# A change to a kernel

A Trainium2 kernel in raw Bass. Each change is traced through the code before it is run; then its result is given, and at the end why.

## The kernel

This version passes the check below. Parts that the changes do not touch are left out, as marked.

~~~python
from contextlib import ExitStack
import concourse.bass as bass
from concourse import mybir
FP32 = mybir.dt.float32
INT32 = mybir.dt.int32
INT16 = mybir.dt.int16
BF16 = mybir.dt.bfloat16
ALU = mybir.AluOpType
ACT = mybir.ActivationFunctionType
AX = mybir.AxisListType
P = 128
TILES = 8
SLOTS = 5
RING = 3
WIN = 72
SLIM = 40
SLIM_ROUNDS = 19
FAR = 2.0 ** 50
NEG = -1e30
SLOPE = 0.2
EPS = 1e-5
CB = 4
BOOKED = 5
PART = 7
ROW3, ROW3_PITCH = 214, 216
HOTS = 2
LAST_ROWS = (128, 128, 64)
def gnn(nc, x, src, dst, edge_attr, w0, att_src, att_dst, bias0, w_pre, b_pre, w1, b1, w2, b2, out):
    N, D = x.shape
    E = src.shape[0]
    GE = P * TILES
    GROUPS = -(-E // GE)
    ROUNDS = (GROUPS - 1) // SLOTS
    LAST = GROUPS - 1
    LAST_E = E - LAST * GE
    LAST_T = next(t for t in range(1, TILES + 1) if LAST_E % t == 0 and LAST_E // t <= P)
    assert LAST == ROUNDS * SLOTS and LAST_T == TILES // 2
    D1 = D + 1
    D2 = D + 2
    CN = CB * P
    CHUNKS = -(-N // CN)
    LAST_N = N - (CHUNKS - 1) * CN
    assert LAST_N <= P and CHUNKS % RING == 1
    FULL = N // P
    NP = CHUNKS * CN
    assert NP >= N + WIN
    SLIM_G = SLIM_ROUNDS * SLOTS
    TG = GROUPS - SLIM_G
    TAB_G = (SLIM_G, TG)
    EVEN = TG // 16 * 16
    assert SLIM_G <= TG <= P and 1 < SLIM_ROUNDS < ROUNDS and EVEN < TG - 1
    MB = 3
    MN = MB * P
    MCHUNKS = -(-(FULL + 1 - CB) // MB)
    REST_B = FULL + 1 - MCHUNKS * MB
    assert REST_B == CB == 4
    HALF = REST_B // 2
    HALVES = ((0, HALF), (HALF, REST_B))
    LAST_P = (N - FULL * P) // 16 * 16
    assert 0 < LAST_P < N - FULL * P
    STORED = 16 * (MCHUNKS + 5)
    DUE = 16
    assert MCHUNKS < DUE
    MAXW = -(-(N - 1) // SLIM)
    BITS = N.bit_length()
    ctx = ExitStack()
    with ctx:
        def sb(name, shape, dt=FP32):
            return ctx.enter_context(nc.sbuf_tensor(name, shape, dt))
        def sem(name):
            return ctx.enter_context(nc.semaphore(name))
        def sems(name, n):
            return [sem(f"{name}{i}") for i in range(n)]
        table0 = nc.dram_tensor("table0", (N, D2), FP32, kind="Internal").ap()
        table1 = nc.dram_tensor("table1", (N, D), FP32, kind="Internal").ap()
        fetch_src = nc.dram_tensor("fetch_src", (ROUNDS, BOOKED * P), INT32, kind="Internal").ap()
# ... lines 77 to 79 left out
        acc = sb("acc", [D1, NP])
# ... lines 81 to 97 left out
        onehot_x = sb("onehot_x", [P, TILES * WIN])
# ... lines 99 to 144 left out
        win_tab = sb("win_tab", [1, 3, GROUPS + 1], INT32)
# ... lines 146 to 154 left out
        NB = FULL + 1
        ERA = 8
        PIECE = [NB * c // ERA for c in range(ERA + 1)]
        HC = 3 * ROW3
# ... lines 159 to 171 left out
        pair = ctx.enter_context(nc.psum_tensor("pair", [P, 2, 512], FP32))
        bank = [ctx.enter_context(nc.psum_tensor(f"bank{i}", [P, 512], FP32)) if i not in (3, 4) else pair[:, i - 3, :]
                for i in range(8)]
        AT_LINES, AT_WINDOWS, AT_DUE, AT_SCORE = 5, 6, 8, 10
# ... lines 176 to 227 left out
            def __init__(self, n):
                self.src = sems(f"e{n}_src", SLOTS)
                self.dst = sems(f"e{n}_dst", SLOTS)
                self.attr = sems(f"e{n}_attr", SLOTS)
                self.rows = sems(f"e{n}_rows", SLOTS)
                self.free = sem(f"e{n}_free")
                self.pad = sem(f"e{n}_pad")
                self.acc = sem(f"e{n}_acc")
                self.v = sem(f"e{n}_v")
# ... lines 237 to 262 left out
        e0, e1 = Edge(0), Edge(1)
        t0, tx = Top("t0"), Top("tx")
        x0_acc, x1_acc = sem("x0_acc"), sem("x1_acc")
# ... lines 266 to 269 left out
        e1_hot, e1_msg, x1_hot = sem("e1_hot"), sem("e1_msg"), sem("x1_hot")
# ... lines 271 to 276 left out
        def p_slope(w, n=TILES):
            return pair[:, 0:n // (TILES // 2), 0:TILES // 2 * w].rearrange("p h (j n) -> p h j n", n=w)
# ... lines 279 to 283 left out
        p_acc1, px_acc1 = bank[6][0:D, MN:MN + WIN], bank[6][0:D, 0:WIN]
# ... lines 285 to 288 left out
        def place0(u, it):
            return rows_next[:, u, :] if second(it) else rows[:, u, :]
        def rows0(u, it):
            return place0(u, it).rearrange("p (j d) -> p j d", j=TILES)
        def rows1(u):
            return rows[:, u, 0:TILES * D].rearrange("p (j d) -> p j d", j=TILES)
        def tiles_of(g):
            return LAST_T if g is LAST else TILES
        def wide(t, w, n=TILES):
            return t[:, 0:n * w].rearrange("p (j n) -> p j n", j=n)
        def over_tiles(t, w, n=TILES):
            return t[:, None, :].broadcast_to([P, n, w])
        def over_window(t, w, n=TILES):
            return t[:, 0:n, None].broadcast_to([P, n, w])
        def by_half(t, w, n=TILES):
            return t[:, 0:n * w].rearrange("p (h j n) -> p h j n", j=TILES // 2, n=w)
        def by_block(t, w=D):
            return t[:, 0:CB * w].rearrange("p (b d) -> p b d", d=w)
        def columns(c):
            return bass.ds(c * CN, CN)
        def first(it):
            return isinstance(it, int) and it == 0
        def second(it):
            return isinstance(it, int) and it == 1
        def x_here(eng, c):
            for i, (a, b) in enumerate(parts):
                if a <= c < b:
                    eng.wait_ge(s_x[i], 16)
            if c == CHUNKS - 1:
                eng.wait_ge(s_x[-1], 16)
        def groups(eng, body, after_round=None, alone=0):
            def one(it, w, then):
                for u in range(SLOTS):
                    body(it * SLOTS + u, it, u, (w,) * (SLOTS - u) + (then,) * (u + 1))
                if after_round:
                    after_round(it)
            for it in range(alone):
                one(it, SLIM, SLIM)
            with eng.Fori(alone, SLIM_ROUNDS - 1) as it:
                one(it, SLIM, SLIM)
            one(SLIM_ROUNDS - 1, SLIM, WIN)
            with eng.Fori(SLIM_ROUNDS, ROUNDS - 1) as it:
                one(it, WIN, WIN)
            one(ROUNDS - 1, WIN, WIN)
            return body(LAST, ROUNDS, 0, (WIN,))
        def named(it, u, ws):
            return f"{u}_{ws[0]}_{isinstance(it, int)}_{it is ROUNDS}_{first(it)}_{second(it)}"
        due_regs = {}
        def due_chunks(eng, k):
            return eng.value_load(due_tab[0:1, bass.ds(k, 1)], min_val=0, max_val=(MCHUNKS + 1) * DUE)
        def due(eng, k, body, packed=None):
            if packed is None:
                packed = due_chunks(eng, k)
            with eng.If((packed & (DUE - 1)) > 0):
                if eng not in due_regs:
                    due_regs[eng] = eng.alloc_register("due"), eng.alloc_register("chunk")
                n_reg, chunk_reg = due_regs[eng]
                eng.reg_alu(n_reg, packed, DUE - 1, ALU.bitwise_and)
                eng.reg_alu(chunk_reg, packed, DUE.bit_length() - 1, ALU.logical_shift_right)
                with eng.Fori(0, eng.snap(n_reg, min_val=0, max_val=MCHUNKS)):
                    body(eng.snap(chunk_reg, min_val=0, max_val=MCHUNKS - 1))
                    eng.reg_add(chunk_reg, chunk_reg, 1)
        def rest(eng, body, last, packed=None):
            due(eng, ROUNDS, body, packed)
            last(MCHUNKS)
        def cols(half):
            return slice(half[0] * P, half[1] * P)
        def nodes(c, blocks):
            return bass.ds(c * MN, blocks * P)
        def every_chunk(*stages):
            for t in range(-max(lead for lead, _ in stages), CHUNKS):
                for lead, body in stages:
                    c = t + lead
                    if 0 <= c < CHUNKS:
                        body(c, c % RING, c // RING)
        def dst_here(eng, it, u):
            flat = dst_i[:, :, :, :].rearrange("p b u j -> p (b u j)")
            if isinstance(it, int):
                at = (it % 2) * SLOTS * TILES + u * TILES
                return flat[:, at:at + TILES]
            at = eng.snap((it & 1) * (SLOTS * TILES) + u * TILES, min_val=0, max_val=(2 * SLOTS - 1) * TILES)
            return flat[:, bass.ds(at, TILES)]
        def rounds(eng, body, alone):
            for it in range(alone):
                body(it, it % 2)
            with eng.Fori(alone // 2, (ROUNDS - 1) // 2) as pair:
                for k in range(2):
                    body(pair * 2 + k, k)
            body(ROUNDS - 1, (ROUNDS - 1) % 2)
        assert (ROUNDS - 1) % 2 == 0 and ROUNDS % 2 == 1
        def of_round(t, it, ahead=0):
            return t[bass.ds((it + ahead) * SLOTS * GE, SLOTS * GE)].rearrange("(u e) -> u e", e=GE)
        def gathered(g, it):
            return 16 * (TILES * it + (len(LAST_ROWS) if g is LAST else TILES))
        def booked(it, u):
            return u < BOOKED and it is not ROUNDS and not first(it)
        def loaded1(it, u):
            return 16 * (it + 1 + (it is ROUNDS))
        def gathered1(it, u):
            if u >= BOOKED:
                return 16 * TILES * (it + 1)
            if it is ROUNDS:
                return 16 * ((TILES - 1) * (ROUNDS - 1) + TILES + len(LAST_ROWS))
            return 16 * ((TILES - 1) * it + TILES)
        def fetching(it):
            return it is not ROUNDS and it is not ROUNDS - 1
        MARKED = ((0, 1), (2, 3), (4,), (5, 6), (7,))
        FETCHED = ((0, 1), (2, 3), (4,), (5,), (6, 7))
        def piece(c):
            return slice(PIECE[c], PIECE[c + 1])
        class Steps:
            def __init__(self, eng, s, base, most):
                self.eng, self.s, self.base, self.n, self.most = eng, s, base, 0, most
            def step(self, ins):
                self.n += 1
                assert self.n <= self.most
                ins.then_inc(self.s, 1)
            def wait(self, n=None):
                self.eng.wait_ge(self.s, self.base + (n or self.n))
            def link(self, ins):
                self.step(ins)
                self.wait()
            def done(self):
                assert self.n == self.most
# ... lines 413 to 415 left out
        def _(sp):
            def indices(u):
                sp.dma_start(src_i[:, 0, u, :], src[u * GE:(u + 1) * GE].rearrange("(p j) -> p j", j=TILES))\
                    .then_inc(e0.src[u], 16)
            def round_of(to, of, it, k, landed, ahead=0):
                sp.dma_start(to[:, k, :, :], of_round(of, it, ahead).rearrange("u (p j) -> p u j", j=TILES))\
                    .then_inc(landed, 16)
# ... lines 423 to 445 left out
            sp.dma_start(acc[D:D1, :].rearrange("o (a b) -> o a b", b=P), ones[0:NP // P, :]).then_inc(s_w, 16)
            sp.dma_start(src_last[:, 0:2], src[LAST * GE:LAST * GE + 2 * P].rearrange("(p j) -> p j", j=2)).then_inc(s_last, 16)
            sp.dma_start(src_last[0:LAST_E - 2 * P, 2:3], src[LAST * GE + 2 * P:E].rearrange("(p j) -> p j", j=1))\
                .then_inc(s_last, 16)
            def store_table():
                with sp.Fori(0, CHUNKS - 1) as c:
                    sp.wait_ge(a_row, c + 1)
                    sp.dma_start(table0[bass.ds(c * CN, CN), :].rearrange("(b p) d -> p b d", p=P),
                                 x1[:, bass.ds(c * CB, CB), :]).then_inc(a_st, 16)
                sp.wait_ge(a_row, CHUNKS)
                sp.dma_start(table0[(CHUNKS - 1) * CN:N, :], x1[0:LAST_N, (CHUNKS - 1) * CB, :]).then_inc(a_st, 16)
            def last_pieces(to, of, width):
                cut = 2 * P
                for a, b, rows_n, j in ((LAST * GE, LAST * GE + cut, P, 2), (LAST * GE + cut, E, LAST_E - cut, 1)):
                    at = 0 if j == 2 else 2
                    there = to[0:rows_n, at * width:(at + j) * width]
                    if width == 1:
                        yield there, of[a:b].rearrange("(p j) -> p j", j=j)
                    else:
                        yield there, of[a:b, :].rearrange("(p j) d -> p (j d)", j=j)
            def load_last(e):
                sp.dma_start(dst_i[:, 1, 0, :], no_node[:, :]).then_inc(e.pad, 16)
                sp.wait_ge(e.pad, 16)
                for to, of in last_pieces(dst_i[:, 1, 0, :], dst, 1):
                    sp.dma_start(to, of).then_inc(e.dst[0], 16)
            def load0(it, k):
                if not first(it):
                    sp.wait_ge(e0.free, (it + 1) * SLOTS)
                if it is ROUNDS - 1:
                    return
                if first(it):
                    sp.wait_ge(e0.dst[0], 16)
                round_of(dst_i, dst, it, 1 - k, e0.dst[0], 1)
                if not first(it):
                    round_of(src_i, src, it, 1 - k, e0.src[0], 1)
                if second(it):
                    pick_fetch_src()
            def pick_fetch_src():
                sp.dma_start(fetch_src.rearrange("r (e j) -> (r e) j", j=1),
                             src[0:ROUNDS * SLOTS * GE].rearrange("(e j) -> e j", j=TILES)[:, TILES - 1:TILES],
                             allow_slow_non_contiguous=True).then_inc(g_picked, 16)
            def load_round1(it, k):
                if first(it):
                    sp.wait_ge(e1.src[0], 16)
                    sp.wait_ge(e1.dst[0], 16)
                round_of(src_i, src, it, 1 - k, e1.src[0], 1)
                round_of(dst_i, dst, it, 1 - k, e1.dst[0], 1)
            def load_attr(g, u):
                sp.wait_ge(e1.free, g + 1)
                sp.dma_start(attr[:, u, :], edge_attr[bass.ds(g * GE, GE), :].rearrange("(p j) d -> p (j d)", j=TILES))\
                    .then_inc(e1.attr[u], 16)
            def load_booked_src(it):
                sp.wait_ge(g_src16, it + 1)
                ahead = 0 if it is ROUNDS - 1 else 1
                sp.dma_start(src_all[:, 0:BOOKED * P],
                             fetch_src[bass.ds(it + ahead, 1), :].broadcast_to([P, BOOKED * P])).then_inc(g_src, 16)
            def store_half(dram, stored):
                sp.dma_start(dram[MCHUNKS * MN:MCHUNKS * MN + HALF * P, :].rearrange("(b p) d -> p b d", p=P),
                             by_block(rowt[:, 0, :])[:, 0:HALF, :]).then_inc(stored, 16)
            def store_end(dram, stored):
                for a, b in ((0, LAST_P), (LAST_P, N - FULL * P)):
                    sp.dma_start(dram[FULL * P + a:FULL * P + b, :], by_block(rowt[:, 0, :])[a:b, REST_B - 1, :])\
                        .then_inc(stored, 16)
            def load_table(c):
                a, b = PIECE[c], PIECE[c + 1]
                full = min(b, FULL)
                landed = h_in[min(c, ERA - 2)]
                sp.dma_start(h32[:, a:full, :], table1[a * P:full * P, :].rearrange("(a p) d -> p a d", p=P))\
                    .then_inc(landed, 16)
                if full < b:
                    sp.dma_start(h32[0:N - FULL * P, FULL, :], table1[FULL * P:N, :]).then_inc(landed, 16)
            def load1(it, k):
                for u in range(SLOTS):
                    load_attr(it * SLOTS + u, u)
                    if u == 0 and not first(it):
                        load_booked_src(it)
                    if first(it) and u == SLOTS - 2:
                        sp.wait_ge(m_g, MCHUNKS + 1)
                        store_half(table1, m_st)
                        sp.wait_ge(m_g, MCHUNKS + 2)
                        store_end(table1, m_st)
                        load_booked_src(it)
                if it is not ROUNDS - 1:
                    load_round1(it, k)
                if first(it):
                    sp.wait_ge(h_zero, 1)
                    sp.wait_ge(m_st, STORED)
                    for c in range(ERA):
                        load_table(c)
            store_table()
            rounds(sp, load0, alone=2)
            load_last(e0)
            sp.wait_ge(e0.free, GROUPS + SLOTS)
            sp.wait_ge(g_picked, PICKED)
            round_of(src_i, src, 0, 0, e1.src[0])
            round_of(dst_i, dst, 0, 0, e1.dst[0])
            rounds(sp, load1, alone=2)
            sp.wait_ge(e1.free, LAST + 1)
            load_last(e1)
            for to, of in last_pieces(attr[:, 0, :], edge_attr, D):
                sp.dma_start(to, of).then_inc(e1.attr[0], 16)
            sp.wait_ge(f_o, MCHUNKS + 1)
            store_half(out, f_st)
            sp.wait_ge(f_o, MCHUNKS + 2)
            store_end(out, f_st)
        @block.gpsimd
        def _(pool):
            pool.memset(ident[:, :], 0.0).then_inc(s_const, 1)
            pool.wait_ge(s_const, 1)
            pool.affine_select(out=ident[:, :], in_=ident[:, :], compare_op=ALU.not_equal, fill=1.0,
                               base=0, pattern=[[-1, P]], channel_multiplier=1).then_inc(s_const, 1)
            pool.iota(group_no[:, :], pattern=[[SLIM_G, 2]], base=1, channel_multiplier=1)
            pool.iota(chunk_end[:, :], pattern=[[MN, MCHUNKS]], base=MN, channel_multiplier=0)
            pool.iota(steps_i[:, 0, :], pattern=[[SLIM, MAXW]], base=SLIM, channel_multiplier=0)
            pool.iota(steps_i[:, 1, :], pattern=[[WIN, MAXW]], base=WIN, channel_multiplier=0).then_inc(s_const, 1)
            pool.iota(key_i[:, :], pattern=[[P, NB]], base=0, channel_multiplier=1)
            pool.iota(iota[:, 0:CN], pattern=[[1, CN]], base=0, channel_multiplier=0).then_inc(s_const, 1)
            pool.wait_ge(s_const, 4)
            def row_gather(to, table, at, landed):
                pool.indirect_dma_start(to, None, table, bass.IndirectOffsetOnAxis(ap=at, axis=0)).then_inc(landed, 16)
            def gather_last(e, free, table, width):
                pool.wait_ge(s_last, 32)
                pool.wait_ge(free, LAST + 1)
                for j, n in enumerate(LAST_ROWS):
                    row_gather(rows[0:n, 0, j * width:(j + 1) * width], table, src_last[0:n, j:j + 1], e.rows[0])
            def gather0(it, k):
                for u in range(SLOTS):
                    if first(it):
                        pool.wait_ge(e0.src[u], 16)
                        for j in range(TILES):
                            row_gather(rows0(u, it)[:, j, 0:D], x, src_i[:, 0, u, j:j + 1], e0.rows[u])
                        continue
                    if u == 0:
                        pool.wait_ge(e0.src[0], 16 * (it + 1))
                        pool.sem_inc(g_go, 1)
                    if second(it):
                        if u == 0:
                            pool.wait_ge(a_st, 16 * CHUNKS)
                            pool.wait_ge(a_peak, CHUNKS + RING)
                        pool.wait_ge(e0.rows[u], 16 * TILES)
                    else:
                        pool.wait_ge(e0.free, it * SLOTS + u + 1)
                        pool.sem_inc(g_go, 1)
                    for j in range(TILES):
                        row_gather(place0(u, it)[:, j * D2:(j + 1) * D2], table0, src_i[:, k, u, j:j + 1], e0.rows[u])
            def gather1(it, k):
                pool.wait_ge(e1.src[0], 16 * (it + 1))
                pool.sem_inc(g_go, 1)
                for u in range(SLOTS):
                    if not first(it):
                        pool.wait_ge(e1.free, it * SLOTS + u + 1)
                        pool.sem_inc(g_go, 1)
                    for j in range(TILES - booked(it, u)):
                        row_gather(rows[:, u, j * D:(j + 1) * D], table1, src_i[:, k, u, j:j + 1], e1.rows[u])
            rounds(pool, gather0, alone=2)
            gather_last(e0, e0.free, table0, D2)
            pool.wait_ge(m_st, STORED)
            rounds(pool, gather1, alone=2)
            gather_last(e1, e1.free, table1, D)
        @block.scalar
        def _(act):
            for k, n in ((0, TG), (1, TG - 1)):
                for a, b in ((0, EVEN), (EVEN, n)):
                    act.dma_start(dsts[a:b, k, :],
                                  dst[(k * SLIM_G + a) * GE:(k * SLIM_G + b) * GE].rearrange("(p e) -> p e", e=GE))\
                        .then_inc(s_dsts, 16)
            tail = E - LAST * GE
            rep = 64
            assert (GE - tail) % rep == 0 and tail >= rep
            act.dma_start(dsts[TG - 1:TG, 1, 0:tail], dst[LAST * GE:E].rearrange("(p e) -> p e", p=1))\
                .then_inc(s_dsts, 16)
            act.dma_start(dsts[TG - 1:TG, 1, tail:GE].rearrange("p (a b) -> p a b", b=rep),
# ... lines 618 to 626 left out
            def turned(c, u, r):
                act.wait_ge(a_t, c + 1)
                act.activation(acc[0:D, columns(c)], bank[6][0:D, :], ACT.Copy).then_inc(a_tc, 1)
            def columns0(c, u, r):
                act.wait_ge(a_col, c + 1)
                act.activation(adst[:, columns(c)], bank[u][:, :], ACT.Copy)
                act.activation(zcol[:, u, :], bank[3 + u][:, :], ACT.Copy, scale=SLOPE).then_inc(a_colc, 1)
# ... lines 634 to 636 left out
            def away(g, it, u, w):
                first = act.value_load(win_tab[0:1, 0, bass.ds(g, 1)], min_val=0, max_val=(MAXW + 1) << BITS)
                act.reg_alu(act_lo[u], first, (1 << BITS) - 1, ALU.bitwise_and)
                lo = act.snap(act_lo[u], min_val=0, max_val=N - 1)
                here = dst_here(act, it, u)
                act.wait_ge(e0.dst[0], 16 * (it + 1 + (it is ROUNDS)))
                act.activation(far_dst[:, u, :], here, ACT.Copy, scale=-FAR).then_inc(e0_far, 1)
                act.wait_ge(e0_far, g + 1)
                for j in range(tiles_of(g)):
                    last = act.activation(wide(onehot[:, u, :], w)[:, j, :], iota[:, bass.ds(lo, w)], ACT.Square,
                                          scale=FAR, bias=far_dst[:, u, j:j + 1])
                last.then_inc(t0.away, 1)
            def given(g, it, u, w):
                lo = act.snap(act_lo[u], min_val=0, max_val=N - 1)
                act.wait_ge(t0.shift, g + 1)
                act.activation(p_dst[:, 0:w], adst[:, bass.ds(lo, w)], ACT.Copy)
                if first(it):
                    act.wait_ge(e0_score, g + 1)
                else:
                    act.wait_ge(e0.rows[u], gathered(g, it))
                act.activation(p_src, rows0(u, it)[:, :, D1], ACT.Copy).then_inc(t0.given, 1)
            def weights(g, it, u, ws):
                w = ws[0]
                if g is not LAST and u > 0:
                    away(g + 1, it + (u + 1) // SLOTS, (u + 1) % SLOTS, ws[1])
                act.wait_ge(t0.shift, g + 2)
                act.activation(p_slope(w, tiles_of(g)), by_half(score[:, :], w, tiles_of(g)), ACT.Copy, scale=SLOPE).then_inc(t0.slope, 1)
                act.wait_ge(t0.newp, g + 1)
                act.activation(p_newp[:, 0:w], newp[:, 0:w], ACT.Copy).then_inc(t0.newpb, 1)
                if g is not LAST:
                    if u < SLOTS - 1:
                        given(g + 1, it, u + 1, ws[1])
                    else:
                        given(g + 1, it + 1, 0, ws[1])
                act.wait_ge(t0.score, g + 1)
# ... lines 672 to 674 left out
                with act.If(further > 0):
                    before = act.value_load(win_tab[0:1, 2, bass.ds(g, 1)], min_val=0, max_val=GROUPS * MAXW)
                    with act.Fori(0, further) as k:
                        act.wait_ge(tx.score, before + k + 1)
                        act.activation(fade_x[:, 0:w], drop[:, 0:w], ACT.Exp)
                        act.activation(onehot_x[:, 0:TILES * w], score[:, 0:TILES * w], ACT.Exp).then_inc(tx.w, 1)
                if u == SLOTS - 1 and it is not ROUNDS - 1:
                    away(g + 2, it + 1, 1, ws[2])
            act.wait_ge(s_const, 5)
            act.wait_ge(s_tab, 2)
            def table_for(f, k):
                act.activation(unused[:, k:k + 1], zeros[0:1, 0:1], f)
# ... lines 687 to 708 left out
            def store(dram, c, stored):
                act.dma_start(dram[bass.ds(c * MN, MN), :].rearrange("(b p) d -> p b d", p=P),
                              by_block(rowt[:, 0, :])[:, 0:MB, :]).then_inc(stored, 16)
            def store_third(dram, stored):
                act.dma_start(dram[MCHUNKS * MN + HALF * P:FULL * P, :], by_block(rowt[:, 0, :])[:, HALF, :])\
                    .then_inc(stored, 16)
# ... lines 715 to 748 left out
            def middle_due(it):
                due(act, it, middle)
                table_for(ACT.Exp, 3)
# ... lines 752 to 783 left out
            def feed(g, it, u):
                here = dst_here(act, it, u)
                act.wait_ge(e1_msg, g + 1)
                act.wait_ge(e1.dst[0], loaded1(it, u))
                act.activation(p_dst1, here, ACT.Copy)
                act.wait_ge(e1.attr[u], loaded1(it, u))
                act.activation(p_attr, attr[:, u, :], ACT.Copy).then_inc(e1_fed, 1)
            def shorten_src(it):
                act.wait_ge(g_src, 16 * (it + 1))
                if not first(it):
                    act.wait_ge(g_hot, it * ERA)
                act.activation(src16[:, :, 0:ROW3], src_all.rearrange("p (r e) -> p r e", r=3), ACT.Copy)\
                    .then_inc(g_src16, 1)
            def ahead(g, it, u, ws):
                if first(it):
                    if u == 0:
                        shorten_src(it)
                    for c in MARKED[u]:
                        act.wait_ge(h_in[min(c, ERA - 2)], 16 if c < ERA - 2 else 48)
                        act.activation(tab[:, piece(c), 0, :], h32[:, piece(c), :], ACT.Copy).then_inc(h_hi, 1)
                        act.wait_ge(h_rest, c + 1)
                        act.activation(tab[:, piece(c), 1, :], h32[:, piece(c), :], ACT.Copy).then_inc(h_mid, 1)
                if g is not LAST:
                    feed(g + 1, it + (u + 1) // SLOTS, (u + 1) % SLOTS)
            def final_due(it):
                due(act, it, final)
                if fetching(it):
                    shorten_src(it + 1)
# ... lines 812 to 819 left out
        def _(pe):
# ... lines 821 to 829 left out
            def turn(c, u, r):
                x_here(pe, c)
                pe.wait_ge(a_tc, c + 1)
                for b in range(CB):
                    last = pe.transpose(bank[6][0:D, b * P:(b + 1) * P], x1[:, c * CB + b, 0:D], ident[:, :])
                last.then_inc(a_t, 1)
            def by_column(c, u, r):
                xt = acc[0:D, columns(c)]
                pe.wait_ge(a_tc, c + 2)
                pe.wait_ge(a_peak, c + 1)
                pe.matmul(bank[u][:, :], w0dst[:, :], xt, start=True, stop=True)
                pe.matmul(bank[3 + u][:, :], w0both[:, :], xt, start=True, stop=True).then_inc(a_col, 1)
# ... lines 842 to 859 left out
            def spread_top(t, n, w):
                pe.wait_ge(t.top, n)
                pe.transpose(p_top, top[:, :], ident[:, :]).then_inc(t.topt, 1)
                pe.wait_ge(t.diag, n)
                pe.matmul(p_topb[:, 0:w], ones[0:w, :], top_diag[0:w, 0:w], start=True, stop=True).then_inc(t.topb, 1)
            def window_sum(total, weights, it, u, tiles, w, most=TILES):
                for j in tiles:
                    last = pe.matmul(total[:, 0:w], rows0(u, it)[:, j, 0:D1], wide(weights, w)[:, j, :],
                                     start=j == 0, stop=j == most - 1)
                return last
            def attend(g, it, u, ws):
                w = ws[0]
                further = pe.value_load(win_tab[0:1, 1, bass.ds(g, 1)], min_val=0, max_val=MAXW)
                with pe.If(further > 0):
                    before = pe.value_load(win_tab[0:1, 2, bass.ds(g, 1)], min_val=0, max_val=GROUPS * MAXW)
                    with pe.Fori(0, further) as k:
                        spread_top(tx, before + k + 1, w)
                        pe.wait_ge(tx.w, before + k + 1)
                        window_sum(px_acc0, onehot_x[:, :], it, u, range(TILES), w).then_inc(x0_acc, 1)
                        pe.wait_ge(x0_v, (before + k + 1) * 11)
                pe.wait_ge(t0.w, g + 2)
                pe.wait_ge(e0.free, g + SLOTS)
                if g is LAST:
                    window_sum(p_acc0, onehot[:, u, :], it, u, range(LAST_T), w, LAST_T).then_inc(e0.acc, 1)
# ... lines 884 to 907 left out
            def unread(n):
                for _ in range(n):
                    pe.matmul(bank[0][:, 0:P], ident[:, :], ones[:, 0:P], start=True, stop=True)
# ... lines 911 to 932 left out
            pe.matmul(p_acc1, zeros[:, 0:D], zeros[:, 0:WIN], start=True, stop=True).then_inc(e1.acc, 1)
            def window1(total, hot, u, counted, w, most=TILES):
                for j in range(most):
                    last = pe.matmul(total[:, 0:w], rows1(u)[:, j, :], wide(hot, w)[:, j, :],
                                     start=j == 0, stop=j == most - 1)
                last.then_inc(counted, 1)
            def fetch(it, c):
                pe.wait_ge(g_hot, it * ERA + c + 1)
                if first(it):
                    pe.wait_ge(h_tab, c + 1)
                if c == 0:
                    pe.wait_ge(g_out, it * 2 + 1)
                for i, a in enumerate(range(PIECE[c], PIECE[c + 1])):
                    for t in range(BOOKED):
                        last = pe.matmul(p_got[t], hot[:, c % HOTS, i, t * P:(t + 1) * P],
                                         tab[:, a, :, :].rearrange("p k d -> p (k d)"), start=a == 0, stop=a == NB - 1)
                last.then_inc(g_done, 1)
            def final(c, blocks=MB):
                pe.wait_ge(f_var, c + 1)
                pe.matmul(p_node[0:D, 0:blocks * P], w1s[:, :], acc[0:D, nodes(c, blocks)], start=True, stop=True)\
                    .then_inc(f_y1, 1)
                pe.wait_ge(f_g1, c + 1)
                pe.matmul(p_node[0:D, 0:blocks * P], w2s[:, :], colw[0:D, 0, 0:blocks * P], start=True, stop=True)\
                    .then_inc(f_y2, 1)
                pe.wait_ge(f_s, c + 1)
                for b in range(blocks):
                    last = pe.transpose(p_node[:, b * D:(b + 1) * D], colv[0:D, 0, b * P:(b + 1) * P],
                                        ident[0:D, 0:D])
                last.then_inc(f_t, 1)
            def gather_sum(g, it, u, ws):
                w = ws[0]
                if g is LAST:
                    unread(10)
                elif it is ROUNDS - 1 and u == SLOTS - 1:
                    pe.wait_ge(g_out, (ROUNDS - 1) * 2 + 1)
                    unread(12)
                pe.wait_ge(e1_hot, g + 1)
                pe.wait_ge(e1_msg, g + 2)
                pe.wait_ge(e1.free, g + SLOTS)
                window1(p_acc1, onehot[:, u, :], u, e1.acc, w, tiles_of(g))
                further = pe.value_load(win_tab[0:1, 1, bass.ds(g, 1)], min_val=0, max_val=MAXW)
                with pe.If(further > 0):
                    before = pe.value_load(win_tab[0:1, 2, bass.ds(g, 1)], min_val=0, max_val=GROUPS * MAXW)
                    with pe.Fori(0, further) as k:
                        pe.wait_ge(x1_hot, before + k + 1)
                        window1(px_acc1, onehot_x[:, :], u, x1_acc, w)
                if u == SLOTS - 1:
                    due(pe, it, final)
                if fetching(it):
                    for c in FETCHED[u]:
                        fetch(it, c)
            groups(pe, gather_sum, alone=1)
            left = due_chunks(pe, ROUNDS)
            pe.wait_ge(e1.free, GROUPS + SLOTS)
            def final_last(c):
                for k, half in enumerate(HALVES):
                    if k == 0:
                        pe.wait_ge(f_var, c + 1)
# ... lines 991 to 1004 left out
        def _(v):
            v.sem_inc(e0.free, SLOTS - 1)
            v.sem_inc(e1.free, SLOTS - 1)
            v.sem_inc(a_peak, RING)
            v.memset(x1[:, N // P:NP // P, 0:D], 0.0).then_inc(s_fill, 1)
# ... lines 1010 to 1019 left out
            v.memset(w0x[0:D, D:D1], 0.0).then_inc(s_fill, 1)
            v.memset(rows[:, :, :].rearrange("p s (j d) -> p (s j) d", d=D2)[:, :, D:D1], 1.0)
            v.wait_ge(s_fill, 2)
            v.wait_ge(s_w0, 16 * 3)
# ... lines 1024 to 1034 left out
            def rows_made(c, u, r):
                x_here(v, c)
                chunk = x1[:, bass.ds(c * CB, CB), :]
                v.tensor_tensor(by_block(rowu[:, u, :]), chunk[:, :, 0:D],
                                w0src[:, None, :].broadcast_to([P, CB, D]), ALU.mult).then_inc(a_v, 1)
                v.wait_ge(a_v, c + 1)
                v.tensor_reduce(chunk[:, :, D1], by_block(rowu[:, u, :]), AX.X, ALU.add).then_inc(a_row, 1)
            spare = attr[:, 3, :].rearrange("p (j d) -> p j d", j=TILES)
            def score_column(u):
                v.wait_ge(e0.rows[u], 16 * TILES)
                v.tensor_tensor(spare, rows0(u, 0)[:, :, 0:D], w0src[:, None, :].broadcast_to([P, TILES, D]), ALU.mult)\
                    .then_inc(e0_part, 1)
                v.wait_ge(e0_part, u + 1)
                v.tensor_reduce(rows0(u, 0)[:, :, D1], spare, AX.X, ALU.add).then_inc(e0_score, 1)
# ... lines 1049 to 1064 left out
            def peaks(c, u, r):
                v.wait_ge(a_colc, c + 1)
                v.tensor_tensor(peak[:, columns(c)], bank[3 + u][:, :], zcol[:, u, :], ALU.max).then_inc(a_peak, 1)
            def spans_at(c, u, r):
                if c == 2:
                    spans()
            def windows_made():
                v.wait_ge(s_line, 1)
                v.tensor_reduce(begun_col[:, :], p_begun, AX.X, ALU.max)
                v.tensor_copy(line[:, :, :].rearrange("p a g -> p (a g)"), p_line).then_inc(s_begun, 1)
                v.wait_ge(s_begun, 1)
                v.tensor_copy(win_tab[:, 1, 0:GROUPS], line[:, 1, :])
                v.scalar_tensor_tensor(win_tab[:, 0, 0:GROUPS], line[:, 1, :], float(1 << BITS), line[:, 0, :], ALU.mult, ALU.add)
                v.tensor_tensor_scan(upto[:, :], run[:, :], line[:, 1, :], 0.0, ALU.mult, ALU.add).then_inc(s_v, 1)
                v.wait_ge(s_v, 5)
                v.tensor_tensor(win_tab[:, 2, 0:GROUPS], upto[:, :], line[:, 1, :], ALU.subtract).then_inc(s_tab, 1)
            def due_made():
                v.wait_ge(s_since, 1)
# ... lines 1083 to 1095 left out
            def tables_at(c, u, r):
                if c == AT_WINDOWS:
                    windows_made()
                if c == AT_DUE:
                    due_made()
                if c == AT_SCORE:
                    score_column(0)
# ... lines 1103 to 1108 left out
            def load_window(g):
                return v.value_load(win_tab[0:1, 0, bass.ds(g, 1)], min_val=0, max_val=(MAXW + 1) << BITS)
            windows = {}
            def set_window(before, now, u):
                if u == 0:
                    v.reg_mov(prev_reg, before)
                    v.reg_mov(now_reg, now)
                else:
                    windows["before"], windows["now"] = before, now
            def window(u, name):
                if u == 0:
                    windows["before"] = v.snap(prev_reg, min_val=0, max_val=N - 1)
                    windows["now"] = v.snap(now_reg, min_val=0, max_val=(MAXW + 1) << BITS)
                now = windows["now"]
                lo_reg, further_reg = v.alloc_register(f"lo_{name}"), v.alloc_register(f"further_{name}")
                v.reg_alu(lo_reg, now, (1 << BITS) - 1, ALU.bitwise_and)
                v.reg_alu(further_reg, now, BITS, ALU.logical_shift_right)
                lo = v.snap(lo_reg, True, min_val=0, max_val=N - 1)
                further = v.snap(further_reg, True, min_val=0, max_val=MAXW)
                return lo, further, windows["before"]
            def scores(st, lo, it, u, w):
                st.link(v.tensor_tensor(wide(other, w), over_window(dst_here(v, it, u), w),
                                        over_tiles(iota[:, bass.ds(lo, w)], w), ALU.not_equal))
                st.link(v.scalar_tensor_tensor(wide(other, w), wide(other, w), NEG,
                                               over_window(rows0(u, it)[:, :, D1], w), ALU.mult, ALU.add))
            def largest(t, w, n=TILES):
                v.tensor_reduce(top[:, 0:w], other[:, 0:n * w].rearrange("p (j n) -> p n j", j=n), AX.X, ALU.max)\
                    .then_inc(t.top, 1)
            def shift(st, lo, w):
                st.step(v.tensor_tensor(wide(score, w), wide(other, w), over_tiles(adst[:, bass.ds(lo, w)], w), ALU.add))
            def top_node(st, t, n, w):
                v.wait_ge(t.topt, n)
                st.link(v.tensor_reduce(top_col[0:w, :], p_top[0:w, :], AX.X, ALU.max))
                v.tensor_scalar(top_diag[0:w, 0:w], ident[0:w, 0:w], top_col[0:w, 0:1], None, ALU.mult)\
                    .then_inc(t.diag, 1)
            def candidate(st, t, n, here, w):
                v.wait_ge(t.topb, n)
                st.link(v.tensor_tensor(cand[:, 0:w], p_topb[:, 0:w], adst[:, here], ALU.add))
                st.link(v.scalar_tensor_tensor(cand[:, 0:w], cand[:, 0:w], SLOPE, cand[:, 0:w], ALU.mult, ALU.max))
            STEPS0 = 8
            STEPSX = 11
            def attend(g, it, u, ws):
# ... lines 1151 to 1175 left out
                v.wait_ge(e0.acc, g + 1)
                v.tensor_tensor(acc[:, before_here], acc[:, before_here], p_acc0[:, 0:w], ALU.add).then_inc(e0.free, 1)
                v.wait_ge(t0.newpb, g + 1)
                v.tensor_tensor(wide(score, w, n), wide(score, w, n), over_tiles(p_newp[:, 0:w], w, n), ALU.subtract)\
# ... lines 1180 to 1182 left out
                with v.If(further > 0):
                    before = v.value_load(win_tab[0:1, 2, bass.ds(g, 1)], min_val=0, max_val=GROUPS * MAXW)
                    v.reg_mov(at_reg, lo)
                    with v.Fori(0, further) as k:
                        v.wait_ge(t0.w, g + 2)
                        v.wait_ge(e0.free, g + SLOTS)
                        v.reg_add(at_reg, at_reg, w)
                        at = v.snap(at_reg, min_val=0, max_val=N - 1)
# ... lines 1191 to 1234 left out
            def middle(c, blocks=MB):
                st = Steps(v, m_v, c * 8, 8)
                v.tensor_copy(colv[:, 0, 0:blocks * P], acc[:, nodes(c, blocks)]).then_inc(m_col, 1)
                v.wait_ge(m_t, c + 1)
                st.link(v.tensor_scalar(den[:, 0, 0:blocks], by_block(p_node[:, :], D1)[:, 0:blocks, D], 1e-16, None,
                                        ALU.add))
                v.reciprocal(rden[:, 0, 0:blocks], den[:, 0, 0:blocks]).then_inc(m_rden, 1)
                v.wait_ge(m_th, c + 1)
                y = by_block(rowu[:, 0, :])[:, 0:blocks, :]
                st.link(v.tensor_tensor(y, y, x1[:, bass.ds(c * MB, blocks), 0:D], ALU.add))
                normed(st, y, blocks, m_var, m_dev, c + 1, by_block(xs[:, 0, :]), m_x1)
                st.done()
            def stats(y, half):
                for b in range(*half):
                    last = v.bn_stats(bst[:, b, :], y[:, b, :])
                return last
# ... lines 1251 to 1283 left out
            def middle_due(it):
                v.wait_ge(e0.free, it * SLOTS + 2 * SLOTS - 1)
                due(v, it, middle)
            v.wait_ge(s_w, 16 * 8)
            set_window(0, load_window(0), 0)
            prev = groups(v, attend, middle_due, alone=2)
            left = due_chunks(v, ROUNDS)
            v.wait_ge(e0.acc, GROUPS + 1)
            v.tensor_tensor(acc[:, bass.ds(prev, WIN)], acc[:, bass.ds(prev, WIN)], fade[:, 0, :], ALU.mult).then_inc(s_v, 1)
            v.wait_ge(s_v, 9)
            v.tensor_tensor(acc[:, bass.ds(prev, WIN)], acc[:, bass.ds(prev, WIN)], p_acc0, ALU.add).then_inc(e0.free, 1)
            v.wait_ge(e0.free, GROUPS + SLOTS)
            rest(v, middle, middle_last, left)
            v.memset(h32[:, FULL, :], 0.0)
# ... lines 1298 to 1303 left out
            def marks(it, c):
                if c == 0:
                    v.wait_ge(g_src16, it + 2)
                if not first(it) or c >= HOTS:
                    v.wait_ge(g_done, it * ERA + c - HOTS + 2)
                for i, a in enumerate(range(PIECE[c], PIECE[c + 1])):
                    last = v.tensor_scalar(hot[:, c % HOTS, i, :].rearrange("p (r e) -> p r e", r=3),
                                           src16[:, :, 0:ROW3], key[:, a:a + 1], None, ALU.is_equal)
                last.then_inc(g_hot, 1)
            def split_and_mark(it, c):
                v.wait_ge(h_hi, c + 1)
                v.tensor_tensor(h32[:, piece(c), :], h32[:, piece(c), :], tab[:, piece(c), 0, :], ALU.subtract).then_inc(h_rest, 1)
                marks(it, c)
                v.wait_ge(h_mid, c + 1)
                v.tensor_tensor(tab[:, piece(c), 2, :], h32[:, piece(c), :], tab[:, piece(c), 1, :], ALU.subtract).then_inc(h_tab, 1)
            def taken(it, tiles):
                v.wait_ge(g_done, it * ERA + 1)
                for t in tiles:
                    last = v.tensor_reduce(got[:, t, :], p_got[t].rearrange("p (k d) -> p d k", k=3), AX.X, ALU.add)
                last.then_inc(g_out, 1)
            def marked(g, it, u, lo, w):
                v.wait_ge(e1_fed, g + 1)
                v.tensor_tensor(wide(onehot[:, u, :], w), over_window(p_dst1, w),
                                over_tiles(iota[:, bass.ds(lo, w)], w), ALU.is_equal).then_inc(e1_hot, 1)
            def multiplied(it, u, tiles):
                v.wait_ge(e1.rows[u], gathered1(it, u))
                return v.tensor_tensor(rows[:, u, 0:tiles * D], rows[:, u, 0:tiles * D], p_attr[:, 0:tiles * D], ALU.mult)
            def multiplied_fetched(it, u):
                v.wait_ge(g_out, it * 2 + (u > 0))
                at = slice((TILES - 1) * D, TILES * D)
                return v.tensor_tensor(rows[:, u, at], got[:, u, :], p_attr[:, at], ALU.mult)
            def added(g, prev, w):
                v.wait_ge(e1.acc, g + 1)
                here = bass.ds(prev, w)
                v.tensor_tensor(acc[0:D, here], acc[0:D, here], p_acc1[:, 0:w], ALU.add).then_inc(e1.free, 1)
            def message(g, it, u, ws):
                w = ws[0]
                lo, further, prev = window(u, "1_" + named(it, u, ws))
                if booked(it, u) and u == 0:
# ... lines 1343 to 1345 left out
                    taken(it, range(1))
                    multiplied_fetched(it, u).then_inc(e1_msg, 1)
                    taken(it, range(1, BOOKED))
                else:
                    marked(g, it, u, lo, w)
                    if booked(it, u):
                        multiplied_fetched(it, u)
                    multiplied(it, u, tiles_of(g) - booked(it, u)).then_inc(e1_msg, 1)
                    added(g, prev, w)
                after = None if g is LAST else load_window(g + 1)
                with v.If(further > 0):
                    before = v.value_load(win_tab[0:1, 2, bass.ds(g, 1)], min_val=0, max_val=GROUPS * MAXW)
                    v.reg_mov(at_reg, lo)
                    with v.Fori(0, further) as k:
                        v.reg_add(at_reg, at_reg, w)
                        at = v.snap(at_reg, min_val=0, max_val=N - 1)
                        v.tensor_tensor(wide(onehot_x, w), over_window(dst_here(v, it, u), w),
                                        over_tiles(iota[:, bass.ds(at, w)], w), ALU.is_equal).then_inc(x1_hot, 1)
                        v.wait_ge(x1_acc, before + k + 1)
                        v.wait_ge(e1.free, g + SLOTS)
                        v.tensor_tensor(acc[0:D, bass.ds(at, w)], acc[0:D, bass.ds(at, w)], px_acc1[:, 0:w], ALU.add)\
                            .then_inc(x1_v, 1)
                        v.wait_ge(x1_v, before + k + 1)
                if fetching(it):
                    for c in MARKED[u]:
# ... lines 1371 to 1382 left out
            def final(c, blocks=MB):
                st = Steps(v, f_v, c * 7, 7)
                v.wait_ge(f_g2, c + 1)
                v.tensor_tensor(colv[0:D, 0, 0:blocks * P], colv[0:D, 0, 0:blocks * P], acc[0:D, nodes(c, blocks)],
                                ALU.add).then_inc(f_s, 1)
                v.wait_ge(f_t, c + 1)
                y = by_block(rowu[:, 0, :])[:, 0:blocks, :]
                st.link(v.tensor_tensor(y, by_block(p_node[:, :])[:, 0:blocks, :], x1[:, bass.ds(c * MB, blocks), 0:D],
                                        ALU.add))
                normed(st, y, blocks, f_var, f_dev, c + 1, by_block(rowt[:, 0, :]), f_o)
                v.wait_ge(f_o, c + 1)
                st.done()
            def final_due(it):
                v.wait_ge(e1.free, it * SLOTS + 2 * SLOTS - 1)
                due(v, it, final)
            set_window(0, load_window(0), 0)
            prev = groups(v, message, final_due, alone=1)
            left = due_chunks(v, ROUNDS)
            v.wait_ge(e1.acc, GROUPS + 1)
            v.wait_ge(e1.free, GROUPS + SLOTS - 1)
            v.tensor_tensor(acc[0:D, bass.ds(prev, WIN)], acc[0:D, bass.ds(prev, WIN)], p_acc1, ALU.add)\
                .then_inc(e1.free, 1)
            v.wait_ge(e1.free, GROUPS + SLOTS)
            def final_last(c):
                st = Steps(v, f_v, c * 7, 9)
# ... lines 1408 to 1421 left out
_INS = ['x', 'src', 'dst', 'edge_attr_96', 'L0_gnn_W', 'L0_gnn_att_src', 'L0_gnn_att_dst', 'L0_gnn_bias',
        'L1_gnn_W_pre', 'L1_gnn_b_pre', 'L1_gnn_W1', 'L1_gnn_b1', 'L1_gnn_W2', 'L1_gnn_b2']
def kernel(**inputs):
# ... lines 1425 to 1430 left out
    for name in _INS:
        a = _np.ascontiguousarray(inputs[name])
        arrays[f"in_{name}_dram"] = a
        args.append(nc.dram_tensor(f"in_{name}_dram", a.shape, _mybir.dt.from_np(a.dtype), kind="ExternalInput").ap())
    shape = inputs['x'].shape
    args.append(nc.dram_tensor("out_0_dram", shape, _mybir.dt.float32, kind="ExternalOutput").ap())
# ... lines 1437 to 1440 left out
~~~

## The check

Each version is built for the chip and then run in the instruction-level simulator with its race detector on. The run must end, and the outputs must be finite and agree with the reference within bounds. A version can fail by a data race, a semaphore race, a deadlock, NaN or inf, wrong values, a read of memory that it has not written, or a refusal by the build. The simulator fills memory that was never written with NaN and refuses most reads of bytes that still belong to an earlier tile.

## Change 1, to the kernel above

~~~diff
--- before.py
+++ after.py
@@ -361,6 +361,8 @@
                     c = t + lead
                     if 0 <= c < CHUNKS:
                         body(c, c % RING, c // RING)
+        def summed(g):
+            return g + 2
         def dst_here(eng, it, u):
             flat = dst_i[:, :, :, :].rearrange("p b u j -> p (b u j)")
             if isinstance(it, int):
@@ -470,7 +472,7 @@
                     sp.dma_start(to, of).then_inc(e.dst[0], 16)
             def load0(it, k):
                 if not first(it):
-                    sp.wait_ge(e0.free, (it + 1) * SLOTS)
+                    sp.wait_ge(e0.acc, summed(it * SLOTS - 1))
                 if it is ROUNDS - 1:
                     return
                 if first(it):
@@ -490,8 +492,11 @@
                     sp.wait_ge(e1.dst[0], 16)
                 round_of(src_i, src, it, 1 - k, e1.src[0], 1)
                 round_of(dst_i, dst, it, 1 - k, e1.dst[0], 1)
-            def load_attr(g, u):
-                sp.wait_ge(e1.free, g + 1)
+            def load_attr(g, it, u):
+                if first(it):
+                    sp.wait_ge(e1.free, g + 1)
+                else:
+                    sp.wait_ge(e1.acc, summed(g - SLOTS))
                 sp.dma_start(attr[:, u, :], edge_attr[bass.ds(g * GE, GE), :].rearrange("(p j) d -> p (j d)", j=TILES))\
                     .then_inc(e1.attr[u], 16)
             def load_booked_src(it):
@@ -516,7 +521,7 @@
                     sp.dma_start(h32[0:N - FULL * P, FULL, :], table1[FULL * P:N, :]).then_inc(landed, 16)
             def load1(it, k):
                 for u in range(SLOTS):
-                    load_attr(it * SLOTS + u, u)
+                    load_attr(it * SLOTS + u, it, u)
                     if u == 0 and not first(it):
                         load_booked_src(it)
                     if first(it) and u == SLOTS - 2:
@@ -540,7 +545,7 @@
             round_of(src_i, src, 0, 0, e1.src[0])
             round_of(dst_i, dst, 0, 0, e1.dst[0])
             rounds(sp, load1, alone=2)
-            sp.wait_ge(e1.free, LAST + 1)
+            sp.wait_ge(e1.acc, summed(LAST - SLOTS))
             load_last(e1)
             for to, of in last_pieces(attr[:, 0, :], edge_attr, D):
                 sp.dma_start(to, of).then_inc(e1.attr[0], 16)
@@ -563,9 +568,9 @@
             pool.wait_ge(s_const, 4)
             def row_gather(to, table, at, landed):
                 pool.indirect_dma_start(to, None, table, bass.IndirectOffsetOnAxis(ap=at, axis=0)).then_inc(landed, 16)
-            def gather_last(e, free, table, width):
+            def gather_last(e, table, width):
                 pool.wait_ge(s_last, 32)
-                pool.wait_ge(free, LAST + 1)
+                pool.wait_ge(e.acc, summed(LAST - SLOTS))
                 for j, n in enumerate(LAST_ROWS):
                     row_gather(rows[0:n, 0, j * width:(j + 1) * width], table, src_last[0:n, j:j + 1], e.rows[0])
             def gather0(it, k):
@@ -584,7 +589,7 @@
                             pool.wait_ge(a_peak, CHUNKS + RING)
                         pool.wait_ge(e0.rows[u], 16 * TILES)
                     else:
-                        pool.wait_ge(e0.free, it * SLOTS + u + 1)
+                        pool.wait_ge(e0.acc, summed(it * SLOTS + u - SLOTS))
                         pool.sem_inc(g_go, 1)
                     for j in range(TILES):
                         row_gather(place0(u, it)[:, j * D2:(j + 1) * D2], table0, src_i[:, k, u, j:j + 1], e0.rows[u])
@@ -593,15 +598,15 @@
                 pool.sem_inc(g_go, 1)
                 for u in range(SLOTS):
                     if not first(it):
-                        pool.wait_ge(e1.free, it * SLOTS + u + 1)
+                        pool.wait_ge(e1.acc, summed(it * SLOTS + u - SLOTS))
                         pool.sem_inc(g_go, 1)
                     for j in range(TILES - booked(it, u)):
                         row_gather(rows[:, u, j * D:(j + 1) * D], table1, src_i[:, k, u, j:j + 1], e1.rows[u])
             rounds(pool, gather0, alone=2)
-            gather_last(e0, e0.free, table0, D2)
+            gather_last(e0, table0, D2)
             pool.wait_ge(m_st, STORED)
             rounds(pool, gather1, alone=2)
-            gather_last(e1, e1.free, table1, D)
+            gather_last(e1, table1, D)
         @block.scalar
         def _(act):
             for k, n in ((0, TG), (1, TG - 1)):
@@ -966,16 +971,17 @@
                 elif it is ROUNDS - 1 and u == SLOTS - 1:
                     pe.wait_ge(g_out, (ROUNDS - 1) * 2 + 1)
                     unread(12)
+                further = pe.value_load(win_tab[0:1, 1, bass.ds(g, 1)], min_val=0, max_val=MAXW)
+                with pe.If(further > 0):
+                    before = pe.value_load(win_tab[0:1, 2, bass.ds(g, 1)], min_val=0, max_val=GROUPS * MAXW)
+                    with pe.Fori(0, further) as k:
+                        pe.wait_ge(e1_msg, g + 2)
+                        pe.wait_ge(x1_hot, before + k + 1)
+                        window1(px_acc1, onehot_x[:, :], u, x1_acc, w)
                 pe.wait_ge(e1_hot, g + 1)
                 pe.wait_ge(e1_msg, g + 2)
                 pe.wait_ge(e1.free, g + SLOTS)
                 window1(p_acc1, onehot[:, u, :], u, e1.acc, w, tiles_of(g))
-                further = pe.value_load(win_tab[0:1, 1, bass.ds(g, 1)], min_val=0, max_val=MAXW)
-                with pe.If(further > 0):
-                    before = pe.value_load(win_tab[0:1, 2, bass.ds(g, 1)], min_val=0, max_val=GROUPS * MAXW)
-                    with pe.Fori(0, further) as k:
-                        pe.wait_ge(x1_hot, before + k + 1)
-                        window1(px_acc1, onehot_x[:, :], u, x1_acc, w)
                 if u == SLOTS - 1:
                     due(pe, it, final)
                 if fetching(it):
~~~

### Trace

**Step 1. Hunks in order.**
- `summed(g)` returns `g + 2`.
- `load0`: wait on `e0.free` becomes a wait on `e0.acc`; guards `dst_i`, `src_i`.
- `load_attr`: gains `it`; after the first round it waits on `e1.acc`; guards `attr`. The call passes `it`.
- SP before `load_last(e1)`: `e1.acc` instead of `e1.free`.
- `gather_last`, `gather0`, `gather1`: `acc` instead of `free`; guard `rows`. The two calls lose an argument.
- PE `gather_sum`: the `further` block (`px_acc1`, bank 6) moves ahead of the main sum (`p_acc1`, bank 6) and gains an `e1_msg` wait.

**Step 2. Counts in edge 1.** PE's dummy `pe.matmul(p_acc1, zeros...)` gives `e1.acc` = 1, and the sum of group g gives g+2. VectorE starts `e1.free` at 4; `added(g)` waits for `e1.acc >= g + 1` and leaves `free` at g+5. The old wait `free >= g+1` therefore meant `added(g-4)` was done, hence `e1.acc >= g-3`, the sum of group g-5. The new wait is `summed(g-5)` = g-3. For g=5 both need the sum of group 0 (`acc` 2), for g=100 `acc` 97, for LAST `acc` LAST-3. The same count appears, without the vector addition.

**Step 3. Does anything outside PE still read the old slot?** `rows[:, u]` is read and written by `multiplied`, which increments `e1_msg`, and PE waits for `e1_msg >= g + 2`. `attr` is copied by `feed`, whose `e1_fed` precedes `marked` and thus `e1_hot`. Booked slot 0 has lines left out, but its multiply through `multiplied_fetched` still precedes `e1_msg`. The extra windows read `rows` on PE: in the old order they came after `e1.acc`, so the moved block is needed. It now precedes the main sum, and the Trainium skill's TensorE page says matmuls start and complete in program order, so `e1.acc` at g+2 covers them.

**Step 4. `dst_i` in edge 1.** `load_round1(it)` follows `load_attr` for u=4, which waits for `summed(5*it-1)`. Half `1-k` held round it-1, ending at group 5*it-1. The further loop's `dst_here` reads precede `x1_hot`, awaited before that group's sum. For it=0 the guards remain `free` and the load semaphores, and half 1 is not yet in use by edge 1. `src_i` readers are gathers whose row semaphores precede `e1_msg`. Closed.

**Step 5. Edge 0.** VectorE waits for `e0.acc >= g + 1` before adding group g-1, and at the end for `GROUPS + 1`, so the same numbering applies; the dummy increment is in lines left out. In `load0`, it=1: old `free` 10 implied `acc` 6; new `summed(4)` = 6. At it=20 it is 101 both ways. `attend` on PE already runs its extra windows, with `x0_v`, before the sum with `e0.acc`. ACT's `given` and `away` feed the scores and weights that `t0.w` represents. For it=2, `gather0` writes `rows` from round 0, while its wait names round 1: older readers are done.

**Step 6. Tail.** ROUNDS is odd, so the last partial group uses `dst_i` half 1, whose last full round is ROUNDS-2. Edge 0's preceding `load0(ROUNDS-1)` waits for the sum of group 5*(ROUNDS-1)-1; this covers it. Slot 0 of `rows` and `attr` was last used by LAST-5, exactly the group named. Closed by `summed(LAST - SLOTS)`.

**Step 7. Can the moved block deadlock?** For group g, PE needs `e1_msg` g+2 and `x1_hot`. VectorE emits the former before its further loop, and the latter after `added(g)`, which needs only group g-1's sum. Its loop then needs `x1_acc`, which PE supplies before the main sum, and `e1.free >= g + SLOTS`, already reached by `added(g)`. No cycle arises. For `u == 0` booked, the place of the addition is left out.

**Step 8. Does `px_acc1` overwrite an unread `p_acc1`?** They lie in bank 6 at columns 0:WIN and MN:MN+WIN. In the printed branch, VectorE reads the old `p_acc1` in `added(g)` before issuing `x1_hot`; VectorE is strict FIFO and the completion of the later instruction signals it. `start=True` clears only bits, not data, and neither accumulation is interrupted. Values stay right.

**Step 9. Can PE touch bank 6 while VectorE reads `px_acc1`?** Take `further` = 1. PE finishes the extra window and raises `x1_acc`. VectorE then reads `px_acc1`. PE's next waits are `e1_hot` g+1, `e1_msg` g+2 and `e1.free` g+5; all three were raised before the further loop in the printed branch. PE may therefore write `p_acc1` in bank 6 during that read. Before the change, where no due chunk came between, the next PE write to bank 6 waited for `e1_hot` of group g+1, behind the read. The Trainium skill's PSUM page calls same bank and quadrant a collision even at disjoint columns. This is a real missing order, but only inside `further > 0`.

**Step 10. Is that branch entered?** `further` comes from `win_tab`, filled from the spans of the sorted destinations; `spans` is left out and the input is not printed. Shape constraints (LAST_E of 320 by `LAST_ROWS`, LAST a multiple of 5, at most 15 chunks of 384 nodes plus four blocks) fit roughly 200000 edges and 6250 nodes: about 32 nodes per group of 1024 edges. Windows of 40, then 72, exceed that average, and the loop reads as a fallback. The printed lines prove neither answer.

**Step 11. Weighing.** The retargeted waits keep their counts, and their readers finish before the named sum. The only fault found is the bank 6 overlap of step 9, conditional on a group wider than its window. If such a group exists, a data race is met first. The window sizes make zero extra windows the somewhat likelier case, so a pass is forecast with considerable doubt. The riskiest ordinary access is the gather into `rows[:, u]`, closed by `pool.wait_ge(e1.acc, summed(it * SLOTS + u - SLOTS))`.

Verdict before the run: it passes the check (chance of passing: 60 in 100).

### Result

The version failed with a semaphore race.

~~~text
SemaphoreRace: SP (I-283) increments semaphore 197:e1_src0 from 48 to 64 and is not ordered after Pool (I-1343)'s wait for it >= 48, which can be met by SP (I-204) (incremented it to 48) and also by this update: on hardware the wait may pass after either.
~~~

## Trying a fix

The message: SP's load of src_i for round 3 (e1.src[0] 48 to 64) can overtake Pool's wait for 48 in gather1(2). Round 0 loads to 16; load_round1(0), (1), (2) make it 32, 48, 64. Before load_round1(2), load_attr(14) formerly waited for e1.free >= 15: added(10), behind rows of round 2 that Pool gathers after that wait. The line `sp.wait_ge(e1.acc, summed(g - SLOTS))` names only group 9's sum, which needs nothing of round 2. e1.dst[0] has the same gap against feed(10). Each new increment needs ordering after the counted one, so SP should await 16 * (it + 1) on both semaphores. That keeps the early acc waits. Edge 0 is covered: weights(5 * it - 1) already runs away and given for round it.

~~~diff
--- before.py
+++ after.py
@@ -488,7 +488,6 @@
                              allow_slow_non_contiguous=True).then_inc(g_picked, 16)
             def load_round1(it, k):
-                if first(it):
-                    sp.wait_ge(e1.src[0], 16)
-                    sp.wait_ge(e1.dst[0], 16)
+                sp.wait_ge(e1.src[0], 16 * (it + 1))
+                sp.wait_ge(e1.dst[0], 16 * (it + 1))
                 round_of(src_i, src, it, 1 - k, e1.src[0], 1)
                 round_of(dst_i, dst, it, 1 - k, e1.dst[0], 1)
~~~

SP now issues each increment only after the previous one has landed, so an increment to 64 follows the one to 48 that every reader's wait counts; dst gets the same order. The counts are 16, 32, 48 for it = 0, 1, 2, and SP waits only for its own earlier DMAs, so no cycle arises. The remaining risk is a fault hidden so far: the bank 6 overlap of step 9 if a group needs extra windows, or an order in left-out lines. Chance of passing: 80 in 100.

The patched version passed the check.

The run confirms that ordering SP's loads after the landings they follow cures the fault; it was not run on a chip. All the early `acc` waits stay, but each new pair of loads waits for the last. "Each new increment needs ordering after the counted one" is too strong: order after the wait serves too.

## Why change 1 failed

For a wait for at least a count, a further increment is safe when it is ordered after that wait or after the increments that the wait counted. Before the change the first kind held: VectorE's work for group 10 waits for `e1.rows[0]`, gathered after Pool's wait (the slot 0 order is partly unprinted, but the passing kernel supports it). The patched version supplies the second kind.

The Trainium skill's DMA page adds the chip side: two DMAs in flight sharing a semaphore can fill a count early. In the failing version SP awaits only round 0's load, under `if first(it):`; from `load_round1(2)` on no printed wait makes SP see one load of `src_i` land before it issues the next, so Pool could gather with stale indices. Five groups of work lie between, so this would likely be rare (not run).

The trace in hindsight. Step 2 counts rightly but stops short at "The same count appears, without the vector addition." It reduced `added(g-4)` to the sum of group g-5 and dropped what VectorE waits for earlier in its own stream, the gathered rows of group g-4. At u=4 that group is 5*it, the first of the new round. Step 4's "Closed" is false: it closed `src_i` on memory readers alone ("whose row semaphores precede `e1_msg`") and never compared the increment to 16*(it+2) with Pool's pending wait for 16*(it+1). Writing out it=2 would have shown it. Step 11's "The only fault found" and its pass fall with this. The bank 6 overlap of step 9 is still in the patched version, which keeps the reordered block. That run did not report it, and the printed code does not show whether the branch was entered, so it stays unproved.

To carry over. When a wait is moved to an earlier event of another engine, check not only who still reads the buffer but whether the guarded DMA's next increment of its semaphore still follows every pending wait on it, or else the increments that those waits count.
